# A change to a kernel

A Trainium2 kernel in raw Bass for eight cores. Each change is traced through the code before it is run; then its result is given, and at the end why.

## The inputs

From the reference program:

~~~python
kernel_name = 'mk_prb_d1_jaxref_1024_6d8bc7'
~~~

The reference program's inputs, by name, type and shape, before any split over the cores:

~~~text
L0_attn_x: float32 [8, 4096, 1024]
L0_attn_Wq: float32 [1024, 1024]
L0_attn_Wk: float32 [1024, 1024]
L0_attn_Wv: float32 [1024, 1024]
L0_attn_Wf: float32 [1024, 256]
L0_attn_g_norm_w: float32 [256]
L0_attn_Wo: float32 [1024, 1024]
L0_ffn_W_r: float32 [1024, 1024]
L0_ffn_W_k: float32 [1024, 1024]
L0_ffn_W_v: float32 [1024, 1024]
L0_ffn_mu_r: float32 [1024]
L0_ffn_mu_k: float32 [1024]
~~~

## The kernel

This version passes the check below. Parts that the changes do not touch are left out, as marked.

~~~python
import contextlib
import numpy as np
import ml_dtypes
import concourse.bass as bass
import concourse.mybir as mybir
from concourse.bass_utils import run_bass_kernel_spmd
F32 = mybir.dt.float32
BF16 = mybir.dt.bfloat16
AF = mybir.ActivationFunctionType
ALU = mybir.AluOpType
# ... lines 11 to 21 stand in the diff
    "v_pt",
    "v_PtT",
# ... lines 24 to 33 left out
    "v_Sp",
# ... lines 35 to 60 stand in the diff
            order += [(kind, 4 * s + g) for g in range(4)]
        order += [("v", 4 * s), ("v", 4 * s + 1), ("v", 4 * s + 2), ("kf", 4 * s)]
# ... lines 63 to 66 left out
    for kind in ("q", "k", "v", "kf"):
        order += [(kind, 4 * s + g) for g in range(4)]
    order += [("wo", p + g) for g in range(4)]
    for kind in ("r", "vf"):
# ... lines 71 to 75 left out
    def wait_ge(self, sem, value):
        if value > self.seen.get(sem, 0):
            self.seen[sem] = value
            self.engine.wait_ge(sem, value)
def build_program(T=4096):
    nc = bass.Bass("TRN2", target_bir_lowering=False, dynamic_dma_scratch_size=4096)
    NCH = T // 128
    NS = T // 256
    x_d = nc.dram_tensor("x", [T, 1024], F32, kind="ExternalInput").ap()
    w_d = {nm: nc.dram_tensor(nm, [1024, 1024], F32, kind="ExternalInput").ap()
           for nm in ("wq", "wk", "wv", "wo", "wrt", "wkt", "wvt")}
    w_d["wf"] = nc.dram_tensor("wf", [1024, 256], F32, kind="ExternalInput").ap()
# ... lines 88 to 90 left out
    identb_d = nc.dram_tensor("identb", [128, 128], BF16, kind="ExternalInput").ap()
# ... lines 92 to 96 left out
    with es:
# ... lines 98 to 101 left out
        w_sb = {nm: sb(nm + "_sb", [128, 8192], BF16)
                for nm in ("wq", "wk", "wv", "wo", "wrt", "wkt", "wvt")}
        w_sb["wf"] = sb("wf_sb", [128, 2048], BF16)
        identb = sb("identb_sb", [128, 128], BF16)
# ... lines 106 to 113 left out
        xnT3 = [t[:].rearrange("p (i t) -> p i t", i=8) for t in xnT]
        xr = sb("xr", [128, 2048], BF16)
        xk = sb("xk", [128, 2048], BF16)
# ... lines 117 to 121 left out
        xb = [sb("xb0", [128, 1024], F32), sb("xb1", [128, 1024], F32)]
        F_sb = [sb("F0", [128, 1024], F32), sb("F1", [128, 1024], F32)]
        t_r = sb("t_r", [128, 2048], F32)
        krelu = [sb("krelu0", [128, 512], BF16), sb("krelu1", [128, 512], BF16)]
# ... lines 126 to 135 left out
        kT = sb("kT", [128, 2048], BF16)
# ... lines 137 to 146 left out
        o_bf = [sb("o_bf0", [128, 1024], BF16), sb("o_bf1", [128, 1024], BF16)]
        oT = [sb("oT0", [128, 1024], BF16), sb("oT1", [128, 1024], BF16)]
# ... lines 149 to 161 left out
        pA = ps("pA", [128, 512])
        pL = ps("pL", [128, 512])
        pO = [ps("pO0", [128, 512]), ps("pO1", [128, 512])]
        pT = ps("pT", [128, 1024], BF16)
        S = {n: es.enter_context(nc.semaphore(n)) for n in SEMS}
        blk = es.enter_context(nc.Block())
        ORDER = dense_order(NS)
        PLACE = {kg: n for n, kg in enumerate(ORDER)}
# ... lines 170 to 175 stand in the diff
            return k_buf[:, a:a + n] if s else oT[a // 1024][:, a % 1024:a % 1024 + n]
        def r_cols(s, g):
            return t_r[:, g * 512:g * 512 + 512] if s else xb[g // 2][:, g % 2 * 512:g % 2 * 512 + 512]
# ... lines 179 to 185 stand in the diff
            else:
# ... lines 187 to 192 left out
            return v_sb if s else xn_bf
# ... lines 194 to 202 stand in the diff
        def _(e):
# ... lines 204 to 211 stand in the diff
                e.dma_start(out=x_of(c), in_=x_d[c * 128:(c + 1) * 128, :]).then_inc(
                    S["d_y%d" % j if s == 1 else "d_x%d" % j], 16)
            def last_gates(s):
                w.wait_ge(S["s_lam"], s + 1)
# ... lines 216 to 224 left out
            def store(c):
                w.wait_ge(S["v_wo"], 2 * c + 2)
                e.dma_start(out=out_d[c * 128:(c + 1) * 128, :], in_=F_of(c)[:]).then_inc(
                    S["d_out%d" % (c % 2)], 16)
# ... lines 229 to 236 stand in the diff
            def out_by_feature(c):
# ... lines 238 to 245 stand in the diff
            load_x(1)
            e.dma_start(out=identb[:], in_=identb_d).then_inc(S["d_id"], 16)
            for csrc, cdst in [(mur_d, mur), (muk_d, muk), (mask4_d, mask4),
                               (utri_d, utri), (gnw_d.partition_broadcast(128), gn)]:
                e.dma_start(out=cdst[:], in_=csrc).then_inc(S["d_const"], 16)
            load_x(2)
            load_x(3)
            def keys_by_token(s):
                w.wait_ge(S["s_k"], 4 * s + 4)
                w.wait_ge(S["t_hk"], 2 * s)
# ... lines 256 to 281 stand in the diff
            w.wait_ge(S["d_out1"], 16 * NS)
        @blk.gpsimd
        def _(e):
            w = Waits(e)
            def load_w(nm):
                e.dma_start(out=w_sb[nm][:].rearrange("p (i c) -> p i c", i=8),
                            in_=w_d[nm].rearrange("(i p) c -> p i c", p=128)).then_inc(S["d_" + nm], 16)
# ... lines 289 to 301 left out
            def square(s, g):
                n = 4 * s + g
                w.wait_ge(S["s_kf"], n + 1)
                w.wait_ge(S["t_vf"], 4 * s)
                w.wait_ge(S["t_r"], 8)
                e.tensor_tensor(out=kact[:, g * 512:(g + 1) * 512], in0=krelu[n % 2][:],
# ... lines 308 to 316 stand in the diff
                            in_=w_d[nm].rearrange("(i p) c -> p i c", p=128)[:, :, half]
                            ).then_inc(S["d_%s%d" % (nm, h2)], 16)
# ... lines 319 to 328 stand in the diff
            for s in range(NS):
                if 1 < s < NS - 1:
                    normalize(s + 1)
                for g in range(4):
# ... lines 333 to 340 stand in the diff
            def free_bank(kind, i):
                n = PLACE[kind, i]
                if n >= 3:
                    before, i3 = ORDER[n - 3]
                    w.wait_ge(S[EVAC[before]], COUNT[before, i3])
# ... lines 346 to 354 left out
            def by_token(kind, i, h2, wt, src, ready=None):
                free_bank(kind, i)
                bank = bank_of(kind, i)
                for d in range(8):
                    if ready is not None:
                        w.wait_ge(ready[0], ready[1] + d // 2 + 1)
                    m = e.matmul(out=bank[:], lhsT=src(d),
                                 rhs=wt[:, d * 1024 + h2 * 512:d * 1024 + h2 * 512 + 512],
                                 start=(d == 0), stop=(d == 7))
# ... lines 364 to 384 stand in the diff
            def kf(s, g):
                w.wait_ge(S["d_wkt"], 16)
# ... lines 387 to 402 stand in the diff
                if s != 1:
# ... lines 404 to 411 left out
            def decays(s):
                w.wait_ge(S["s_e"], s + 1)
                w.wait_ge(S["v_hilo"], s + 1)
                if s == 1:
                    w.wait_ge(S["v_lg"], 2)
                e.matmul(out=pL[:], lhsT=utri[:], rhs=l_hi[:], start=True, stop=False)
# ... lines 418 to 424 stand in the diff
                    w.wait_ge(S["v_am"], c)
# ... lines 426 to 429 left out
                                     rhs=q_cols(s, o, 128), start=(ii == 0), stop=(ii == 1))
# ... lines 431 to 437 stand in the diff
                                    identity=identb[:])
                m.then_inc(S["t_ST"], 1)
            def logits(c):
# ... lines 441 to 457 left out
# ... lines 458 to 468 stand in the diff
# ... lines 469 to 472 left out
                m.then_inc(S["t_hk"], 1)
# ... lines 474 to 479 left out
                m.then_inc(S["t_hv"], 1)
            def weights_by_slot(c):
                s, j = c // 2, c % 2
# ... lines 483 to 488 stand in the diff
                m.then_inc(S["t_PtT"], 1)
            def token_weights(c):
                s, j = c // 2, c % 2
                w.wait_ge(S["v_PtT"], 2 * c + 2)
# ... lines 493 to 502 left out
            def read_out(c):
# ... lines 504 to 511 left out
                for h in range(4):
# ... lines 513 to 518 left out
                    if h % 2 == 1:
                        m.then_inc(S["t_o"], 1)
# ... lines 521 to 539 stand in the diff
# ... lines 540 to 544 left out
# ... lines 545 to 612 stand in the diff
                updates(c0 - 1)
# ... lines 614 to 690 left out
# ... lines 691 to 699 stand in the diff
# ... lines 700 to 705 left out
            def norm_stats(s):
# ... lines 707 to 716 left out
# ... lines 717 to 722 stand in the diff
                w.wait_ge(S["t_PtT"], c - 1)
                e.tensor_tensor(out=Pt[j][:], in0=sm_e[j], in1=lam[:, j * 256:(j + 1) * 256],
                                op=ALU.mult).then_inc(S["v_pt"], 1)
            def weights_by_slot(c):
                j = c % 2
                w.wait_ge(S["t_PtT"], c + 1)
# ... lines 729 to 734 left out
            def mask_b(c):
                w.wait_ge(S["t_B"], c + 1)
                w.wait_ge(S["t_o"], 2 * c)
                e.scalar_tensor_tensor(out=Bm[:], in0=pA[:], scalar=-1.0, in1=mask4[:],
                                       op0=ALU.mult, op1=ALU.mult).then_inc(S["v_bm"], 1)
# ... lines 740 to 749 left out
            def key_decay(c):
# ... lines 751 to 772 left out
            def value_state_bf(c):
# ... lines 774 to 777 left out
                for n in (0, 1):
                    half = slice(n * 256, (n + 1) * 256)
# ... lines 780 to 782 left out
            def weight_sums(c):
                j = c % 2
                w.wait_ge(S["s_sme"], c + 1)
                seq(e.reduce_sum(out=ssm[:, 4 * j:4 * j + 4],
                                 in_=sm_e[j].rearrange("p (h m) -> p h m", h=4), axis=AX))
                after()
                e.reciprocal(out=rs[:, 4 * j:4 * j + 4], in_=ssm[:, 4 * j:4 * j + 4]).then_inc(S["v_rs"], 1)
            def mean_squares(s, cols=slice(0, 8)):
                w.wait_ge(S["v_rs"], 2 * s + cols.stop // 4)
                seq(e.tensor_tensor(out=v2[:, cols], in0=rs[:, cols], in1=rs[:, cols], op=ALU.mult))
                after()
                w.wait_ge(S["s_ssq"], 8 * s + cols.stop)
                w.wait_ge(S["s_rms"], rms_before(s))
                e.tensor_tensor(out=v3[:, cols], in0=ssq[:, cols], in1=v2[:, cols], op=ALU.mult
                                ).then_inc(S["v_v3"], 1)
            def out_scale(s, cols=slice(0, 8)):
                w.wait_ge(S["s_rms"], rms_before(s) + 1 + cols.start // 4)
                w.wait_ge(S["v_osc"], 8 * s)
                seq(e.tensor_tensor(out=osc[:, cols], in0=rstd[:, cols], in1=rs[:, cols], op=ALU.mult))
                after()
            def normalize_out(c):
                j = c % 2
                for h in range(4):
                    hs = slice(h * 256, (h + 1) * 256)
                    e.scalar_tensor_tensor(out=o_bf[j][:, hs], in0=o_bf[j][:, hs],
# ... lines 808 to 814 stand in the diff
                w.wait_ge(S["s_ssq"], min(8 * s, 8))
# ... lines 816 to 819 left out
            def mix_r(s, tiles):
                w.wait_ge(S["t_r"], 4 * s)
                for i in tiles:
                    b = i * 256
                    m = e.scalar_tensor_tensor(out=xr[:, b:b + 256], in0=xk[:, b:b + 256],
                                               scalar=mur[:, i:i + 1], in1=xnT3[s % 2][:, i, 15:271],
# ... lines 826 to 832 stand in the diff
                    seq(e.tensor_tensor(out=o_bf[n][:].rearrange("p (i t) -> p i t", i=4),
# ... lines 834 to 836 left out
                for i in range(8):
                    b = i % 4 * 256
# ... lines 839 to 848 stand in the diff
# ... lines 849 to 870 left out
            def slots_by_slot(s):
                w.wait_ge(S["t_ST"], s + 1)
                w.wait_ge(S["t_B"], 2 * s)
                e.tensor_copy(out=ST[:], in_=pT[:, 0:512]).then_inc(S["v_ST"], 1)
            def logits(c):
# ... lines 876 to 878 left out
                w.wait_ge(S["s_lam"], s + 1)
# ... lines 880 to 883 left out
                e.reduce_max(out=negmax[:, j:j + 1], in_=sm_lg, axis=AX, negate=True
# ... lines 885 to 894 stand in the diff
                                       in1=bank_of("vf", n)[:], op0=ALU.add, op1=ALU.mult
                                       ).then_inc(S["v_vf"], 1)
            def add_attention(c, h2):
# ... lines 898 to 912 stand in the diff
            seq(e.memset(xnT3[0][:, :, 15], 0.0))
# ... lines 914 to 920 stand in the diff
# ... lines 921 to 926 left out
# ... lines 927 to 985 stand in the diff
# ... lines 986 to 1065 left out
            out_scale(s, first)
# ... lines 1067 to 1075 stand in the diff
                add_attention(c, 0)
                add_attention(c, 1)
        @blk.scalar
        def _(e):
# ... lines 1080 to 1086 left out
            def norm_rstd(s):
# ... lines 1088 to 1093 left out
                e.activation(out=lnr[:], in_=lnr[:], func=AF.Exp, scale=-0.5).then_inc(S["s_rstd"], 1)
            def q(s, g):
                w.wait_ge(S["t_q"], COUNT["q", 4 * s + g])
                if s > 1:
                    w.wait_ge(S["t_lg"], 2 * s)
# ... lines 1099 to 1119 stand in the diff
                e.copy(out=v_of(s)[:, g * 512:(g + 1) * 512], in_=bank_of("v", 4 * s + g)[:]
                       ).then_inc(S["s_v"], 1)
            def kf(s, g):
                n = 4 * s + g
                w.wait_ge(S["t_kf"], n + 1)
# ... lines 1125 to 1132 stand in the diff
                    w.wait_ge(S["v_mixk"], 18)
# ... lines 1134 to 1143 left out
            def decays(s):
                w.wait_ge(S["t_d"], s + 1)
                w.wait_ge(S["v_pt"], 2 * s)
                w.wait_ge(S["d_row"], 16 * s)
                seq(e.activation(out=lam[:], in_=pL[:], func=AF.Exp))
                e.activation(out=linv[:], in_=pL[:], func=AF.Exp, scale=-1.0).then_inc(S["s_lam"], 1)
            def softmax_exp(c):
                j = c % 2
                w.wait_ge(S["v_max"], c + 1)
                w.wait_ge(S["v_pt"], c - 1)
                w.wait_ge(S["v_hilo"], 2)
                w.wait_ge(S["s_gate"], 2)
                e.activation(out=sm_e[j], in_=sm_lg, func=AF.Exp, bias=negmax[:, j:j + 1]
# ... lines 1157 to 1163 stand in the diff
                    w.wait_ge(S["t_o"], 2 * c + half + 1)
                    e.copy(out=o_bf[j][:, half * 512:(half + 1) * 512], in_=pO[half][:]
                           ).then_inc(S["s_ocp"], 1)
            def squares(c):
                s, j = c // 2, c % 2
# ... lines 1169 to 1185 stand in the diff
                        scratch = k_buf[:, hs]
                    e.activation(out=scratch, in_=o_bf[j][:, hs], func=AF.Square,
                                 accum_out=ssq[:, 4 * j + h:4 * j + h + 1]).then_inc(S["s_ssq"], 1)
            def out_rstd(s, cols=slice(0, 8)):
                w.wait_ge(S["v_v3"], rms_before(s) + 1 + cols.start // 4)
                w.wait_ge(S["v_osc"], 8 * s)
                seq(e.activation(out=rstd[:, cols], in_=v3[:, cols], func=AF.Ln, scale=1.0 / 256.0,
                                 bias=c_eps[:, 0:1]))
# ... lines 1194 to 1208 stand in the diff
            q(0, 0)
# ... lines 1210 to 1213 left out
# ... lines 1214 to 1261 stand in the diff
# ... lines 1262 to 1287 left out
            s, c0, c1 = NS - 1, NCH - 2, NCH - 1
# ... lines 1289 to 1313 left out
            r(s, 2)
# ... lines 1315 to 1320 stand in the diff
    x = np.ascontiguousarray(np.asarray(inputs["L0_attn_x"], dtype=f32))
# ... lines 1322 to 1351 left out
~~~

## The check

Each version is built for the chip and then run in the instruction-level simulator with its race detector on. The run must end, and the outputs must be finite and agree with the reference within bounds. A version can fail by a data race, a semaphore race, a deadlock, NaN or inf, wrong values, a read of memory that it has not written, or a refusal by the build. The simulator fills memory that was never written with NaN and refuses most reads of bytes that still belong to an earlier tile.

## Change 1, to the kernel above

~~~diff
--- before.py
+++ after.py
@@ -11,11 +11,13 @@
 AX = mybir.AxisListType.X
 EPS = 1e-5
 SCALE = 0.0625
+ROOT_HALF = 0.5 ** 0.5
 SEMS = (
-    "d_id", "d_const", "d_x0", "d_x1", "d_y0", "d_y1", "d_F0", "d_F1", "d_out0", "d_out1",
+    "d_id", "d_const", "d_x0", "d_x1", "d_y0", "d_y1", "d_F0", "d_F1", "d_F2", "d_F3", "d_out0", "d_out1",
     "d_row", "d_lbc", "d_letc", "d_kT", "d_xT0", "d_xT1", "d_oT0", "d_oT1",
-    "d_wq0", "d_wq1", "d_wk", "d_wrt", "d_wf", "d_wv", "d_wkt", "d_wvt0", "d_wvt1", "d_wo",
+    "d_wq0", "d_wq1", "d_wk0", "d_wk1", "d_wrt0", "d_wrt1", "d_wf", "d_wv0", "d_wv1", "d_wkt", "d_wvt0", "d_wvt1", "d_wo",
     "v_seq",
+    "v_xT",
     "v_init",
     "v_ln",
     "v_mixr", "v_mixk",
@@ -35,26 +37,26 @@
     "v_ST",
     "v_lg",
     "v_max",
-    "v_wvt",
     "v_vf",
     "v_wo",
     "s_seq", "s_rstd", "s_q", "s_k", "s_r", "s_v", "s_kf", "s_ocp", "s_ssq", "s_rms",
-    "s_e", "s_l", "s_lam", "s_gate", "s_sme", "s_xT",
-    "g_xn", "g_kact",
+    "s_e", "s_l", "s_lam", "s_gate", "s_sme", "s_xT", "s_oT", "s_lT",
+    "g_xn", "g_kact", "g_x",
     "t_q", "t_k", "t_r", "t_v", "t_kf", "t_vf", "t_wo", "t_f", "t_d",
-    "t_A", "t_ST", "t_lg", "t_hk", "t_hv", "t_PtT", "t_B", "t_o", "t_xT",
+    "t_A", "t_ST", "t_lg", "t_hk", "t_hv", "t_PtT", "t_B", "t_o", "t_xT", "t_oT", "t_lT",
 )
 EVAC = {"q": "s_q", "k": "s_k", "r": "s_r", "v": "s_v", "kf": "s_kf", "vf": "v_vf", "wo": "v_wo"}
 def dense_order(ns):
-    order = [("q", g) for g in (0, 1, 4, 5, 2, 3, 6, 7)]
-    for kind in ("k", "r"):
-        order += [(kind, g) for g in range(8)]
-    order += [("v", g) for g in range(4)]
+    order = []
+    for kind in ("q", "k"):
+        order += [(kind, g) for g in (0, 1, 4, 5, 2, 3, 6, 7)]
+    for kind in ("v", "r"):
+        order += [(kind, g) for g in (0, 2, 4, 6, 1, 3, 5, 7)]
     order += [("kf", g) for g in range(4)]
-    order += [("vf", g) for g in range(4)]
-    order += [("v", 4), ("v", 5), ("kf", 4), ("v", 6), ("kf", 5), ("v", 7), ("kf", 6), ("kf", 7)]
+    order += [("vf", g) for g in (0, 2, 1, 3)]
+    for kind in ("kf", "vf"):
+        order += [(kind, 4 + g) for g in range(4)]
     order += [("wo", g) for g in range(4)]
-    order += [("vf", 4 + g) for g in range(4)]
     for s in range(2, ns - 1):
         p = 4 * (s - 1)
         for kind in ("q", "k", "r"):
@@ -170,6 +172,8 @@
         COUNT = {kg: sum(1 for o in ORDER[:n + 1] if o[0] == kg[0]) for n, kg in enumerate(ORDER)}
         q_first = F_sb[1][:].bitcast(BF16)
         t_e1 = o_bf[1][:].bitcast(F32)
+        xk_second = F_sb[0][:].bitcast(BF16)
+        x_third = xr[:].bitcast(F32)
         def q_cols(s, a, n):
             return q_buf[:, a:a + n] if s else q_first[:, a:a + n]
         def k_cols(s, a, n):
@@ -179,7 +183,9 @@
         def x_of(c):
             if c // 2 == 1:
                 return t_r[:, c % 2 * 1024:c % 2 * 1024 + 1024]
-            return F_sb[c % 2][:] if c // 2 == 2 else xb[c % 2][:]
+            if c // 2 == 2:
+                return F_sb[1][:] if c % 2 else x_third
+            return xb[c % 2][:]
         def wait_x(w, s, j):
             if s == 1:
                 w.wait_ge(S["d_y%d" % j], 16)
@@ -194,9 +200,11 @@
         def xr_of(s):
             return kact if s == 1 else xr
         def xk_of(s):
-            return xr if s == 1 else xk
+            return xk_second if s == 1 else xk
         def rms_before(s):
             return s + (s > 0)
+        def bank_T(n):
+            return pA[:].bitcast(BF16) if n % 2 else pT[:]
         def bank_of(kind, i):
             return pD[PLACE[kind, i] % 3]
         @blk.sync
@@ -204,8 +212,12 @@
             w = Waits(e)
             def load_x(c):
                 s, j = c // 2, c % 2
-                if s == 2:
-                    w.wait_ge(S["t_lg"], 2 * j)
+                if c == 4:
+                    w.wait_ge(S["d_wvt0"], 16)
+                    w.wait_ge(S["t_r"], 8)
+                if c == 5:
+                    w.wait_ge(S["d_wvt1"], 16)
+                    w.wait_ge(S["t_lg"], 2)
                 if s > 2:
                     w.wait_ge(S["d_out%d" % j], 16)
                     w.wait_ge(S["g_xn"], c - 1)
@@ -229,8 +241,9 @@
             def tokens_by_feature(c):
                 s, j = c // 2, c % 2
                 w.wait_ge(S["g_xn"], c + 1)
-                w.wait_ge(S["t_v"], 4 * (s - 1))
+                w.wait_ge(S["t_v"], 8 if s == 2 else 4 * (s - 1))
                 w.wait_ge(S["t_f"], s - 1)
+                w.wait_ge(S["s_ssq"], 8)
                 w.wait_ge(S["v_mixk"], 9 * (s - 1))
                 e.dma_start_transpose(out=xnT3[s % 2][:, :, 16 + j * 128:144 + j * 128],
                                       in_=xn_bf[:, j * 1024:(j + 1) * 1024]).then_inc(S["d_xT%d" % j], 16)
@@ -238,8 +251,6 @@
                 j = c % 2
                 w.wait_ge(S["v_osc"], 4 * c + 4)
                 w.wait_ge(S["t_wo"], 2 * (c - 1))
-                w.wait_ge(S["t_A"], 2)
-                w.wait_ge(S["t_xT"], 6)
                 e.dma_start_transpose(out=oT[j][:].rearrange("p (i t) -> p i t", i=8), in_=o_bf[j][:]
                                       ).then_inc(S["d_oT%d" % j], 16)
             load_x(0)
@@ -256,26 +267,29 @@
                 e.dma_start_transpose(out=kT[:].rearrange("p (n f) -> p n f", n=16), in_=k_buf[:]
                                       ).then_inc(S["d_kT"], 16)
             last_gates(0)
-            load_x(4)
-            load_x(5)
-            for s in range(1, NS):
+            last_gates(1)
+            for c in (4, 5):
+                load_x(c)
+            for c in (4, 5):
+                tokens_by_feature(c)
+            for c in (0, 1):
+                store(c)
+            for c in (6, 7):
+                load_x(c)
+            for s in range(2, NS):
                 keys_by_token(s)
                 out_by_feature(2 * s - 2)
                 out_by_feature(2 * s - 1)
                 if s < NS - 1:
                     tokens_by_feature(2 * s + 2)
                     tokens_by_feature(2 * s + 3)
-                if 1 < s < NS - 2:
+                if s < NS - 2:
                     load_x(2 * s + 4)
                     load_x(2 * s + 5)
                 last_gates(s)
                 store(2 * s - 2)
                 store(2 * s - 1)
-                if s == 1:
-                    load_x(6)
-                    load_x(7)
             out_by_feature(2 * NS - 2)
-            out_by_feature(2 * NS - 1)
             store(2 * NS - 2)
             store(2 * NS - 1)
             w.wait_ge(S["d_out0"], 16 * NS)
@@ -308,9 +322,14 @@
                                 in1=krelu[n % 2][:], op=ALU.mult).then_inc(S["g_kact"], 1)
             def add_x(c):
                 j = c % 2
-                w.wait_ge(S["v_vf"], 2 * c + 2)
+                w.wait_ge(S["v_vf"], max(COUNT["vf", 2 * c], COUNT["vf", 2 * c + 1]))
                 e.dma_start(out=F_of(c)[:], in_=x_d[c * 128:(c + 1) * 128, :], accum_op=ALU.add
-                            ).then_inc(S["d_F%d" % j], 16)
+                            ).then_inc(S["d_F%d" % (c % 4)], 16)
+            def last_x(g):
+                j, half = g // 2, slice(g % 2 * 512, g % 2 * 512 + 512)
+                w.wait_ge(S["v_vf"], COUNT["vf", 4 * (NS - 1) + g])
+                e.tensor_tensor(out=F_sb[j][:, half], in0=xb[j][:, half], in1=F_sb[j][:, half],
+                                op=ALU.add).then_inc(S["g_x"], 1)
             def load_half(nm, h2):
                 half = slice(h2 * 512, (h2 + 1) * 512)
                 e.dma_start(out=w_sb[nm][:].rearrange("p (i c) -> p i c", i=8)[:, :, half],
@@ -319,10 +338,14 @@
             load_half("wq", 0)
             load_half("wq", 1)
             normalize(0)
-            load_w("wk")
+            load_half("wk", 0)
             normalize(1)
-            for nm in ("wrt", "wf", "wv", "wkt"):
-                load_w(nm)
+            load_half("wk", 1)
+            load_w("wf")
+            for nm in ("wv", "wrt"):
+                load_half(nm, 0)
+                load_half(nm, 1)
+            load_w("wkt")
             load_half("wvt", 0)
             load_half("wvt", 1)
             load_w("wo")
@@ -333,8 +356,11 @@
                     square(s, g)
                 if s == 1:
                     normalize(2)
-                add_x(2 * s)
-                add_x(2 * s + 1)
+                if s < NS - 1:
+                    add_x(2 * s)
+                    add_x(2 * s + 1)
+            for g in range(4):
+                last_x(g)
         @blk.tensor
         def _(e):
             w = Waits(e)
@@ -364,21 +390,22 @@
                 m.then_inc(S["t_" + kind], 1)
             def q(s, g):
                 w.wait_ge(S["d_wq%d" % (g // 2)], 16)
-                w.wait_ge(S["s_xT"], min(2 * s + 2, 4))
+                w.wait_ge(S["s_xT"], min(s + 1, 2))
+                w.wait_ge(S["v_xT"], min(s + 1, 2))
                 w.wait_ge(S["d_xT0"], 16 * (s - 1))
                 w.wait_ge(S["d_xT1"], 16 * (s - 1))
                 by_feature("q", s, g, w_sb["wq"], lambda d: xnT3[s % 2][:, d, 16:272])
             def k(s, g):
-                w.wait_ge(S["d_wk"], 16)
+                w.wait_ge(S["d_wk%d" % (g // 2)], 16)
                 by_feature("k", s, g, w_sb["wk"], lambda d: xnT3[s % 2][:, d, 16:272])
             def r(s, g):
-                w.wait_ge(S["d_wrt"], 16)
+                w.wait_ge(S["d_wrt%d" % (g % 2)], 16)
                 w.wait_ge(S["v_mixr"], 8 * s + 8)
                 j = g // 2
                 by_token("r", 4 * s + g, g % 2, w_sb["wrt"],
                          lambda d: xr_of(s)[:, d * 256 + j * 128:d * 256 + j * 128 + 128])
             def v(s, g):
-                w.wait_ge(S["d_wv"], 16)
+                w.wait_ge(S["d_wv%d" % (g % 2)], 16)
                 j = g // 2
                 by_token("v", 4 * s + g, g % 2, w_sb["wv"],
                          lambda d: xnT3[s % 2][:, d, 16 + j * 128:144 + j * 128])
@@ -387,16 +414,27 @@
                 w.wait_ge(S["v_mixk"], 9 * s + 8)
                 by_feature("kf", s, g, w_sb["wkt"], lambda d: xk_of(s)[:, d * 256:(d + 1) * 256])
             def vf(s, g):
-                w.wait_ge(S["v_wvt"], 2 * (g % 2) + 2)
+                w.wait_ge(S["d_wvt%d" % (g % 2)], 16)
                 j = g // 2
                 by_token("vf", 4 * s + g, g % 2, w_sb["wvt"],
                          lambda d: kact[:, d * 256 + j * 128:d * 256 + j * 128 + 128],
                          ready=(S["g_kact"], 4 * s))
             def wo(c, h2):
                 w.wait_ge(S["d_wo"], 16)
-                w.wait_ge(S["d_oT%d" % (c % 2)], 16 * (c // 2 + 1))
+                w.wait_ge(S["s_oT"], min(c + 1, 2))
+                w.wait_ge(S["d_oT%d" % (c % 2)], 16 * (c // 2 - (c == NCH - 1)))
+                if c == NCH - 1:
+                    w.wait_ge(S["s_lT"], 2)
                 by_token("wo", 2 * c + h2, h2, w_sb["wo"],
                          lambda d: oT[c % 2][:, d * 128:(d + 1) * 128])
+            def last_out(n):
+                w.wait_ge(S["v_osc"], 4 * NCH - 2 + 2 * n)
+                w.wait_ge(S["v_PtT"], 2 * NCH)
+                w.wait_ge(S["v_bm"], NCH)
+                for i in range(4 * n, 4 * n + 4):
+                    m = e.transpose(out=bank_T(n)[:, i * 128:(i + 1) * 128],
+                                    in_=o_bf[1][:, i * 128:(i + 1) * 128], identity=identb[:])
+                m.then_inc(S["t_lT"], 1)
             def gates(s):
                 w.wait_ge(S["d_wf"], 16)
                 bank = pO[0] if s == 1 else pL
@@ -418,7 +456,8 @@
                 e.matmul(out=pL[:], lhsT=utri[:], rhs=l_lo[:], start=False, stop=True).then_inc(S["t_d"], 1)
             def scores(c):
                 s, j = c // 2, c % 2
-                w.wait_ge(S["s_k"], 4 * s + 4)
+                w.wait_ge(S["s_k"], COUNT["k", 4 * s + 3])
+                w.wait_ge(S["s_xT"], 4)
                 if j == 0:
                     w.wait_ge(S["v_bm"], c)
                 else:
@@ -431,7 +470,8 @@
                 m.then_inc(S["t_A"], 1)
             def slots_by_slot(s):
                 w.wait_ge(S["v_PtT"], 4 * s)
-                w.wait_ge(S["s_xT"], 6)
+                w.wait_ge(S["s_xT"], 4)
+                w.wait_ge(S["s_oT"], min(s, 2))
                 w.wait_ge(S["v_Sp"], s + 1)
                 for n in range(4):
                     m = e.transpose(out=pT[:, n * 128:(n + 1) * 128], in_=Sp[:, n * 128:(n + 1) * 128],
@@ -458,11 +498,11 @@
                 m.then_inc(S["t_lg"], 1)
             def updates(c):
                 s, j = c // 2, c % 2
-                w.wait_ge(S["s_xT"], 6)
+                w.wait_ge(S["s_xT"], min(4 + 2 * s, 6))
                 w.wait_ge(S["s_e"], 2)
-                w.wait_ge(S["d_kT"], 16 * s)
+                w.wait_ge(S["d_kT"], 16 * (s - 1))
                 w.wait_ge(S["v_Sp"], s + 1)
-                w.wait_ge(S["s_v"], 4 * s + 2 * j + 2)
+                w.wait_ge(S["s_v"], COUNT["v", 4 * s + 2 * j + 1])
                 w.wait_ge(S["s_ocp"], 2 * c)
                 for h in range(4):
                     for ii in (0, 1):
@@ -483,6 +523,8 @@
                 w.wait_ge(S["v_pt"], c + 1)
                 w.wait_ge(S["v_ST"], s + 1)
                 w.wait_ge(S["v_PtT"], 2 * c)
+                if c > 2:
+                    w.wait_ge(S["s_oT"], 2)
                 for n in (0, 1):
                     m = e.transpose(out=pT[:, n * 128:(n + 1) * 128], in_=Pt[j][:, n * 128:(n + 1) * 128],
                                     identity=identb[:])
@@ -521,19 +563,36 @@
             def first_tokens(c):
                 w.wait_ge(S["d_id"], 16)
                 w.wait_ge(S["g_xn"], c + 1)
-                w.wait_ge(S["s_xT"], c)
+                w.wait_ge(S["v_xT" if c % 2 else "s_xT"], c // 2)
                 for i in range(8):
-                    m = e.transpose(out=pT[:, i * 128:(i + 1) * 128],
+                    m = e.transpose(out=bank_T(c)[:, i * 128:(i + 1) * 128],
                                     in_=xn_bf[:, c % 2 * 1024 + i * 128:c % 2 * 1024 + i * 128 + 128],
                                     identity=identb[:])
                 m.then_inc(S["t_xT"], 1)
             def first_keys(n):
-                w.wait_ge(S["s_k"], 2 * n + 2)
+                w.wait_ge(S["s_k"], COUNT["k", 2 * n + 1])
+                w.wait_ge(S["s_xT"], 2)
+                w.wait_ge(S["v_xT"], 2)
+                for i in range(8):
+                    m = e.transpose(out=bank_T(n)[:, i * 128:(i + 1) * 128],
+                                    in_=k_cols(0, n * 1024 + i * 128, 128), identity=identb[:])
+                m.then_inc(S["t_xT"], 1)
+            def second_keys(n):
+                w.wait_ge(S["s_k"], 8)
+                w.wait_ge(S["v_PtT"], 4)
                 w.wait_ge(S["s_xT"], 4 + n)
                 for i in range(8):
                     m = e.transpose(out=pT[:, i * 128:(i + 1) * 128],
-                                    in_=k_cols(0, n * 1024 + i * 128, 128), identity=identb[:])
+                                    in_=k_cols(1, n * 1024 + i * 128, 128), identity=identb[:])
                 m.then_inc(S["t_xT"], 1)
+            def first_out(c):
+                w.wait_ge(S["v_osc"], 4 * c + 4)
+                w.wait_ge(S["s_xT"], 6)
+                w.wait_ge(S["v_PtT"], 4 + 2 * c)
+                for i in range(8):
+                    m = e.transpose(out=pT[:, i * 128:(i + 1) * 128],
+                                    in_=o_bf[c][:, i * 128:(i + 1) * 128], identity=identb[:])
+                m.then_inc(S["t_oT"], 1)
             first_tokens(0)
             first_tokens(1)
             q(0, 0)
@@ -545,68 +604,77 @@
             for s in (0, 1):
                 q(s, 2)
                 q(s, 3)
-            for g in range(4):
-                k(0, g)
+            for s in (0, 1):
+                k(s, 0)
+                k(s, 1)
+            k(0, 2)
+            k(0, 3)
             first_keys(0)
-            k(1, 0)
+            k(1, 2)
             first_keys(1)
-            for g in (1, 2, 3):
-                k(1, g)
-            for s in (0, 1):
-                for g in range(4):
-                    r(s, g)
             gates(0)
+            k(1, 3)
+            gates(1)
             scores(0)
-            gates(1)
-            for g in range(4):
-                v(0, g)
+            v(0, 0)
+            scores(1)
+            v(0, 2)
             decays(0)
-            scores(1)
+            v(1, 0)
+            v(1, 2)
             slots_by_slot(0)
+            v(0, 1)
+            logits(0)
+            v(0, 3)
+            updates(0)
+            v(1, 1)
+            weights_by_slot(0)
+            v(1, 3)
+            r(0, 0)
+            token_weights(0)
+            r(0, 2)
+            read_out(0)
+            logits(1)
+            r(1, 0)
+            r(1, 2)
+            updates(1)
+            weights_by_slot(1)
+            r(0, 1)
+            decays(1)
+            r(0, 3)
+            token_weights(1)
+            second_keys(0)
+            r(1, 1)
+            r(1, 3)
+            read_out(1)
+            second_keys(1)
+            scores(2)
             kf(0, 0)
             kf(0, 1)
-            logits(0)
-            updates(0)
+            scores(3)
+            first_out(0)
             kf(0, 2)
+            slots_by_slot(1)
             kf(0, 3)
-            weights_by_slot(0)
-            vf(0, 0)
-            token_weights(0)
-            vf(0, 1)
-            read_out(0)
-            logits(1)
-            vf(0, 2)
-            vf(0, 3)
-            decays(1)
-            updates(1)
-            weights_by_slot(1)
-            v(1, 0)
-            token_weights(1)
-            v(1, 1)
-            scores(2)
-            kf(1, 0)
-            read_out(1)
-            v(1, 2)
-            scores(3)
-            kf(1, 1)
-            v(1, 3)
-            slots_by_slot(1)
-            kf(1, 2)
-            kf(1, 3)
             logits(2)
             updates(2)
-            wo(0, 0)
-            wo(0, 1)
+            vf(0, 0)
+            vf(0, 2)
             weights_by_slot(2)
-            wo(1, 0)
-            wo(1, 1)
-            vf(1, 0)
+            vf(0, 1)
+            vf(0, 3)
             token_weights(2)
-            vf(1, 1)
+            kf(1, 0)
             read_out(2)
+            first_out(1)
             logits(3)
-            vf(1, 2)
-            vf(1, 3)
+            for g in (1, 2, 3):
+                kf(1, g)
+            for g in range(4):
+                vf(1, g)
+            for c in (0, 1):
+                wo(c, 0)
+                wo(c, 1)
             for s in range(2, NS - 1):
                 c0, c1 = 2 * s, 2 * s + 1
                 q(s, 0)
@@ -691,9 +759,12 @@
             r(s, 3)
             for g in range(4):
                 vf(s, g)
-            for c in (c0, c1):
-                wo(c, 0)
-                wo(c, 1)
+            wo(c0, 0)
+            last_out(0)
+            last_out(1)
+            wo(c0, 1)
+            wo(c1, 0)
+            wo(c1, 1)
         @blk.vector
         def _(e):
             w = Waits(e)
@@ -717,6 +788,10 @@
                 after()
                 e.tensor_scalar_mul(out=negm[:], in0=mv[:].rearrange("p (j n) -> p j n", j=2)[:, :, 0],
                                     scalar1=-1.0).then_inc(S["v_ln"], 1)
+            def first_tokens(s):
+                w.wait_ge(S["t_xT"], 2 * s + 2)
+                e.tensor_copy(out=xnT3[s][:, :, 144:272],
+                              in_=bank_T(1).rearrange("p (i t) -> p i t", i=8)).then_inc(S["v_xT"], 1)
             def weights(c):
                 s, j = c // 2, c % 2
                 w.wait_ge(S["s_sme"], c + 1)
@@ -808,7 +883,8 @@
                                            scalar=osc[:, 4 * j + h:4 * j + h + 1], in1=gn[:],
                                            op0=ALU.mult, op1=ALU.mult).then_inc(S["v_osc"], 1)
             def mix_difference(s):
-                w.wait_ge(S["s_xT"], min(2 * s + 2, 4))
+                w.wait_ge(S["s_xT"], min(s + 1, 2))
+                w.wait_ge(S["v_xT"], min(s + 1, 2))
                 w.wait_ge(S["d_xT0"], 16 * (s - 1))
                 w.wait_ge(S["d_xT1"], 16 * (s - 1))
                 w.wait_ge(S["t_kf"], 4 * s)
@@ -826,7 +902,8 @@
                                                op0=ALU.mult, op1=ALU.add)
                     m.then_inc(S["v_mixr"], 1)
             def mix_second():
-                w.wait_ge(S["s_xT"], 4)
+                w.wait_ge(S["s_xT"], 2)
+                w.wait_ge(S["v_xT"], 2)
                 w.wait_ge(S["v_mixk"], 9)
                 for n in (0, 1):
                     t = slice(4 * n, 4 * n + 4)
@@ -839,10 +916,9 @@
                     e.scalar_tensor_tensor(out=kact[:, i * 256:i * 256 + 256], in0=o_bf[i // 4][:, b:b + 256],
                                            scalar=mur[:, i:i + 1], in1=xnT3[1][:, i, 15:271],
                                            op0=ALU.mult, op1=ALU.add).then_inc(S["v_mixr"], 1)
-                w.wait_ge(S["t_r"], 4)
                 for i in range(8):
                     b = i % 4 * 256
-                    e.scalar_tensor_tensor(out=xr[:, i * 256:i * 256 + 256], in0=o_bf[i // 4][:, b:b + 256],
+                    e.scalar_tensor_tensor(out=xk_second[:, i * 256:i * 256 + 256], in0=o_bf[i // 4][:, b:b + 256],
                                            scalar=muk[:, i:i + 1], in1=xnT3[1][:, i, 15:271],
                                            op0=ALU.mult, op1=ALU.add).then_inc(S["v_mixk"], 1)
                 e.tensor_copy(out=xnT3[0][:, :, 15], in_=xnT3[1][:, :, 271]).then_inc(S["v_mixk"], 1)
@@ -885,10 +961,11 @@
                              ).then_inc(S["v_max"], 1)
             def gated_ffn(s, g):
                 n = 4 * s + g
-                w.wait_ge(S["t_vf"], n + 1)
-                w.wait_ge(S["s_r"], n + 1)
+                w.wait_ge(S["t_vf"], COUNT["vf", n])
+                w.wait_ge(S["s_r"], COUNT["r", n])
                 if s == 1:
-                    w.wait_ge(S["g_xn"], 6)
+                    w.wait_ge(S["t_kf"], 8)
+                    w.wait_ge(S["g_xn"], 4 + g // 2 * 2)
                 else:
                     w.wait_ge(S["d_out%d" % (g // 2)], 16 * s)
                 e.scalar_tensor_tensor(out=F_of(2 * s + g // 2)[:, g % 2 * 512:g % 2 * 512 + 512], in0=r_cols(s, g), scalar=1.0,
@@ -898,15 +975,12 @@
                 j = c % 2
                 f = F_of(c)[:, h2 * 512:(h2 + 1) * 512]
                 w.wait_ge(S["t_wo"], 2 * c + h2 + 1)
-                w.wait_ge(S["d_F%d" % j], 16 * (c // 2 + 1))
+                if c < NCH - 2:
+                    w.wait_ge(S["d_F%d" % (c % 4)], 16 * (c // 4 + 1))
+                else:
+                    w.wait_ge(S["g_x"], 2 * j + h2 + 1)
                 e.tensor_tensor(out=f, in0=bank_of("wo", 2 * c + h2)[:], in1=f, op=ALU.add
                                 ).then_inc(S["v_wo"], 1)
-            def halve_wvt(h2):
-                w.wait_ge(S["d_wvt%d" % h2], 16)
-                for n in (0, 1):
-                    t = w_sb["wvt"][:].rearrange("p (i c) -> p i c", i=8)[
-                        :, n * 4:n * 4 + 4, h2 * 512:(h2 + 1) * 512]
-                    e.tensor_scalar_mul(out=t, in0=t, scalar1=0.5).then_inc(S["v_wvt"], 1)
             for t, val in ((c_eps, EPS), (c_one, 1.0), (letc, 0.0), (G, 0.0), (Gv, 0.0), (Hbf, 0.0),
                            (Hv, 0.0), (PtTz[0], 0.0), (PtTz[1], 0.0)):
                 seq(e.memset(t[:], val))
@@ -914,7 +988,9 @@
             after()
             e.memset(krelu[0][:], 0.0).then_inc(S["v_init"], 1)
             norm_stats(0)
+            first_tokens(0)
             norm_stats(1)
+            first_tokens(1)
             w.wait_ge(S["d_const"], 16 * 5)
             first, last = slice(0, 4), slice(4, 8)
             mix_difference(0)
@@ -927,59 +1003,54 @@
             slots(0)
             split_log(1)
             slots_by_slot(0)
-            halve_wvt(0)
             logits(0)
             key_state(0)
             weights(0)
             value_state(0)
             weights_by_slot(0)
-            halve_wvt(1)
-            gated_ffn(0, 0)
+            key_decay(0)
             mask_b(0)
-            key_decay(0)
-            gated_ffn(0, 1)
             logits(1)
             value_state_bf(0)
-            gated_ffn(0, 2)
+            weight_sums(0)
             weights(1)
-            weight_sums(0)
-            weight_sums(1)
-            gated_ffn(0, 3)
-            mean_squares(0, first)
-            weights_by_slot(1)
             key_state(1)
             value_state(1)
-            mask_b(1)
+            weights_by_slot(1)
+            mean_squares(0, first)
             key_decay(1)
             slots(1)
+            mask_b(1)
+            out_scale(0, first)
+            normalize_out(0)
+            value_state_bf(1)
             mask_a(2)
-            value_state_bf(1)
+            weight_sums(1)
             mask_a(3)
             slots_by_slot(1)
-            out_scale(0, first)
-            normalize_out(0)
-            norm_stats(2)
+            mean_squares(0, last)
+            out_scale(0, last)
+            normalize_out(1)
             logits(2)
             key_state(2)
-            mean_squares(0, last)
             weights(2)
             value_state(2)
-            out_scale(0, last)
-            normalize_out(1)
             weights_by_slot(2)
-            add_attention(0, 0)
-            add_attention(0, 1)
-            add_attention(1, 0)
-            add_attention(1, 1)
-            gated_ffn(1, 0)
+            gated_ffn(0, 0)
+            key_decay(2)
+            gated_ffn(0, 2)
             mask_b(2)
-            key_decay(2)
-            gated_ffn(1, 1)
+            gated_ffn(0, 1)
+            gated_ffn(0, 3)
             logits(3)
             value_state_bf(2)
-            gated_ffn(1, 2)
-            gated_ffn(1, 3)
             weight_sums(2)
+            norm_stats(2)
+            for g in range(4):
+                gated_ffn(1, g)
+            for c in (0, 1):
+                add_attention(c, 0)
+                add_attention(c, 1)
             for s in range(2, NS - 1):
                 c0, c1 = 2 * s, 2 * s + 1
                 weights(c0 - 1)
@@ -1067,9 +1138,9 @@
             normalize_out(c0)
             mean_squares(s, last)
             gated_ffn(s, 0)
-            gated_ffn(s, 1)
             out_scale(s, last)
             normalize_out(c1)
+            gated_ffn(s, 1)
             gated_ffn(s, 2)
             gated_ffn(s, 3)
             for c in (c0, c1):
@@ -1099,21 +1170,22 @@
                 e.activation(out=q_cols(s, g * 512, 512), in_=bank_of("q", 4 * s + g)[:],
                              func=AF.Silu).then_inc(S["s_q"], 1)
             def k(s, g):
-                w.wait_ge(S["t_k"], 4 * s + g + 1)
+                w.wait_ge(S["t_k"], COUNT["k", 4 * s + g])
                 if s > 1:
                     w.wait_ge(S["t_A"], 2 * s)
-                    w.wait_ge(S["d_kT"], 16 * (s - 1))
+                    w.wait_ge(S["t_xT"], 8)
+                    w.wait_ge(S["d_kT"], 16 * (s - 2))
                 e.activation(out=k_cols(s, g * 512, 512), in_=bank_of("k", 4 * s + g)[:],
                              func=AF.Silu).then_inc(S["s_k"], 1)
             def r(s, g):
-                w.wait_ge(S["t_r"], 4 * s + g + 1)
+                w.wait_ge(S["t_r"], COUNT["r", 4 * s + g])
                 w.wait_ge(S["g_xn"], 4)
                 if s > 1:
                     w.wait_ge(S["v_vf"], 4 * s)
                 e.activation(out=r_cols(s, g), in_=bank_of("r", 4 * s + g)[:],
                              func=AF.Tanh, scale=0.5).then_inc(S["s_r"], 1)
             def v(s, g):
-                w.wait_ge(S["t_v"], 4 * s + g + 1)
+                w.wait_ge(S["t_v"], COUNT["v", 4 * s + g])
                 w.wait_ge(S["t_xT"], 4)
                 if s > 1:
                     w.wait_ge(S["t_o"], 4 * s)
@@ -1125,8 +1197,8 @@
                 w.wait_ge(S["g_kact"], n - 1)
                 if s > 1:
                     w.wait_ge(S["s_ssq"], 8 * s)
-                e.activation(out=krelu[n % 2][:], in_=bank_of("kf", n)[:], func=AF.Relu
-                             ).then_inc(S["s_kf"], 1)
+                e.activation(out=krelu[n % 2][:], in_=bank_of("kf", n)[:], func=AF.Relu,
+                             scale=ROOT_HALF).then_inc(S["s_kf"], 1)
             def gate_log(s):
                 w.wait_ge(S["t_f"], s + 1)
                 if s == 1:
@@ -1157,7 +1229,9 @@
                              ).then_inc(S["s_sme"], 1)
             def read_out(c):
                 j = c % 2
-                w.wait_ge(S["d_oT%d" % j], 16 * (c // 2))
+                if c // 2 == 1:
+                    w.wait_ge(S["t_oT"], c - 1)
+                w.wait_ge(S["d_oT%d" % j], 16 * (c // 2 - 1))
                 w.wait_ge(S["v_mixk"], 18)
                 w.wait_ge(S["v_Sp"], c + 1 if c < 2 else 2)
                 for half in (0, 1):
@@ -1169,17 +1243,18 @@
                 w.wait_ge(S["s_ocp"], 2 * c + 2)
                 w.wait_ge(S["v_v3"], rms_before(s))
                 if s == 0:
-                    w.wait_ge(S["t_kf"], 4)
+                    w.wait_ge(S["t_v"], 8)
+                    w.wait_ge(S["t_f"], 1)
                 elif s < NS - 1:
                     w.wait_ge(S["g_kact"], 4 * s + 4)
                 else:
                     w.wait_ge(S["t_A"], NCH)
-                    w.wait_ge(S["d_kT"], 16 * (NS - 1))
+                    w.wait_ge(S["d_kT"], 16 * (NS - 2))
                 w.wait_ge(S["s_ssq"], 4 * c)
                 for h in range(4):
                     hs = slice(h * 256, (h + 1) * 256)
                     if s == 0:
-                        scratch = xk[:, hs]
+                        scratch = xnT3[0][:, h, 16:272]
                     elif s < NS - 1:
                         scratch = krelu[h // 2][:, h % 2 * 256:h % 2 * 256 + 256]
                     else:
@@ -1194,15 +1269,28 @@
                 after()
                 e.activation(out=rstd[:, cols], in_=rstd[:, cols], func=AF.Exp, scale=-0.5
                              ).then_inc(S["s_rms"], 1)
+            def last_out(n):
+                half = slice(n * 512, n * 512 + 512)
+                w.wait_ge(S["t_lT"], n + 1)
+                w.wait_ge(S["t_wo"], 2 * (NCH - 2))
+                e.copy(out=oT[1][:, half], in_=bank_T(n)[:, half]).then_inc(S["s_lT"], 1)
             def first_keys(n):
                 w.wait_ge(S["t_xT"], 5 + n)
+                e.copy(out=kT[:, n * 1024:(n + 1) * 1024], in_=bank_T(n)).then_inc(S["s_xT"], 1)
+            def second_keys(n):
+                w.wait_ge(S["t_xT"], 7 + n)
+                w.wait_ge(S["t_hk"], 2)
                 e.copy(out=kT[:, n * 1024:(n + 1) * 1024], in_=pT[:]).then_inc(S["s_xT"], 1)
+            def first_out(c):
+                w.wait_ge(S["t_oT"], c + 1)
+                w.wait_ge(S["t_A"], 2)
+                w.wait_ge(S["t_xT"], 6)
+                e.copy(out=oT[c][:], in_=pT[:]).then_inc(S["s_oT"], 1)
             def first_tokens(s):
-                for c in (2 * s, 2 * s + 1):
-                    w.wait_ge(S["t_xT"], c + 1)
-                    w.wait_ge(S["v_init"], 1)
-                    e.copy(out=xnT3[s][:, :, 16 + c % 2 * 128:144 + c % 2 * 128],
-                           in_=pT[:].rearrange("p (i t) -> p i t", i=8)).then_inc(S["s_xT"], 1)
+                w.wait_ge(S["t_xT"], 2 * s + 1)
+                w.wait_ge(S["v_init"], 1)
+                e.copy(out=xnT3[s][:, :, 16:144],
+                       in_=bank_T(0).rearrange("p (i t) -> p i t", i=8)).then_inc(S["s_xT"], 1)
             norm_rstd(0)
             first_tokens(0)
             norm_rstd(1)
@@ -1214,48 +1302,59 @@
             for s in (0, 1):
                 q(s, 2)
                 q(s, 3)
-            for g in range(4):
-                k(0, g)
+            for s in (0, 1):
+                k(s, 0)
+                k(s, 1)
+            k(0, 2)
+            k(0, 3)
             first_keys(0)
-            k(1, 0)
+            k(1, 2)
             first_keys(1)
-            for g in (1, 2, 3):
-                k(1, g)
-            for s in (0, 1):
-                for g in range(4):
-                    r(s, g)
             gate_log(0)
+            k(1, 3)
+            gate_log(1)
             v(0, 0)
+            v(0, 2)
+            decays(0)
+            v(1, 0)
+            v(1, 2)
             v(0, 1)
-            gate_log(1)
-            v(0, 2)
             v(0, 3)
-            decays(0)
+            softmax_exp(0)
+            v(1, 1)
+            v(1, 3)
+            r(0, 0)
+            r(0, 2)
+            read_out(0)
+            softmax_exp(1)
+            r(1, 0)
+            squares(0)
+            r(1, 2)
+            r(0, 1)
+            decays(1)
+            out_rstd(0, slice(0, 4))
+            r(0, 3)
+            second_keys(0)
+            r(1, 1)
+            r(1, 3)
+            read_out(1)
+            second_keys(1)
+            squares(1)
             kf(0, 0)
             kf(0, 1)
-            softmax_exp(0)
+            first_out(0)
+            out_rstd(0, slice(4, 8))
             kf(0, 2)
             kf(0, 3)
-            read_out(0)
-            softmax_exp(1)
-            squares(0)
-            decays(1)
-            out_rstd(0, slice(0, 4))
-            v(1, 0)
-            v(1, 1)
+            softmax_exp(2)
             kf(1, 0)
-            read_out(1)
-            v(1, 2)
-            squares(1)
+            read_out(2)
+            first_out(1)
             kf(1, 1)
-            v(1, 3)
+            softmax_exp(3)
             kf(1, 2)
             kf(1, 3)
             norm_rstd(2)
-            softmax_exp(2)
-            out_rstd(0, slice(4, 8))
-            read_out(2)
-            softmax_exp(3)
             squares(2)
             for s in range(2, NS - 1):
                 c0, c1 = 2 * s, 2 * s + 1
@@ -1315,6 +1414,8 @@
             squares(c1)
             r(s, 3)
             out_rstd(s, slice(4, 8))
+            last_out(0)
+            last_out(1)
     return nc
 def _prep_inputs(inputs):
     f32 = np.float32
~~~

### Trace

1. Hunks in order.
- Names: `ROOT_HALF`; semaphores `d_F2/3`, halves for `wk`, `wrt`, `wv`, plus `v_xT`, `s_oT`, `s_lT`, `g_x`, `t_oT`, `t_lT`; `v_wvt` goes.
- `dense_order`: new rotation of the three `pD` banks.
- Aliases: `xk_second` on `F_sb[0]`, `x_third` on `xr`; `x_of`, `xk_of`; `bank_T` = `pT`, or `pA` as bf16.
- Sync: `load_x(4/5)`, `tokens_by_feature`, `out_by_feature`, reordered prologue, last transpose removed.
- Pool: `add_x` counts, `last_x`, half loads.
- PE: waits, `last_out`, `second_keys`, `first_out`, new prologue.
- Vector: `first_tokens`, `mix_second`, `gated_ffn`, `add_attention`, no `halve_wvt`, new order.
- Scalar: COUNT waits, Relu scale, scratch in `xnT3[0]`, new evacuations, new order.

2. Does PE emission match `ORDER`? k runs (0,0),(0,1),(1,0),(1,1),(0,2),(0,3),(1,2),(1,3), which is 0,1,4,5,2,3,6,7. v and r run 0,2,4,6,1,3,5,7. Then kf 0-3, vf 0,2,1,3, kf 4-7, vf 4-7, wo 0-3. All match. Scalar evacuates k, v, r, kf in those orders, and Vector runs `gated_ffn` 0,2,1,3. `free_bank` uses COUNT, so the rotation holds.

3. Do the counts follow? `updates(0)` needs v0 and v1: COUNT of v1 is 5, covering v0. `updates(1)`: v3 gives 6. `first_keys(0)`: k1 gives 2; `first_keys(1)`: k3 gives 6. `add_x(0)`: max of vf0 = 1 and vf1 = 3; `add_x(1)`: 4. `gated_ffn` waits on `COUNT["r", n]`. These are the needed values.

4. Scaling: Relu(√0.5·z) squared is half of relu², replacing the halved `wvt`; `vf` now waits on `d_wvt%d`. A float scale is legal for ScalarE.

5. Bank `pA` as bf16: 512 fp32 becomes 1024 bf16, one bank. `first_tokens(3)` waits `v_xT` 1, after Vector's read. `first_keys(1)` waits `v_xT` 2. `scores` waits `s_xT` 4: two token copies plus two key copies. Transposes write bf16 from bf16. Vector and Scalar write separate halves of `xnT3`, and q and `mix_difference` wait for both.

6. Bank `pT`: `second_keys(0)` waits `v_PtT` 4 and `s_xT` 4, and `second_keys(1)` waits 5. `first_out(0)` waits `s_xT` 6; `slots_by_slot(1)` waits `s_oT` 1; `weights_by_slot(2)` waits `v_ST` 2; `first_out(1)` waits `v_PtT` 6; the next use, c = 3, waits `s_oT` 2. Each write has its evacuation before it, also as the Trainium skill's PSUM page requires by bank.

7. `kT`: scalar `second_keys` waits `t_hk` 2, after `updates(1)`. `updates(2)` waits `s_xT` 6. Transposing DMAs begin at s = 2, so `d_kT` 16*(s-1) for `updates` is 16 at s = 2. Scalar k(2) replaces it with `t_xT` 8. At the end, s = 2..15 gives 14 DMAs = 224 = 16*(NS-2).

8. `oT`: `first_out` copies wait `t_A` 2 and `t_xT` 6, since `oT` held the first keys. wo(2) waits `d_oT0` 16, first posted for c = 2. c = 30 waits 240, fifteen DMAs; c = 31 waits 224, from c = 3..29. Scalar `read_out(4)` waits 16 on `d_oT0`. These agree.

9. `xk_second` in `F_sb[0]`: written by `mix_second`, read by kf(1) after `v_mixk` 17, and overwritten by `gated_ffn(1, 0)` after `w.wait_ge(S["t_kf"], 8)`. `x_third` in `xr`: `load_x(4)` waits `t_r` 8, the last reader of `xr` being r(0). `mix_r(2)` comes after the transposes, which need `g_xn`. `F_sb[1]`: `t_lg` 2 before the load, `g_xn` 6 before `gated_ffn(1, 2)`. `F_of` is left out; the `r_cols` and `d_out` waits fit xb for the first pair.

10. `squares(0)` writes `xnT3[0]` columns 16:272. PE readers are closed by `t_v` 8 and `t_f` 1. Is Vector's mixing closed? Scalar passed `v_mixk` 18 in `read_out(0)`. The later DMA into it waits `s_ssq` 8, both squares.

11. Deadlock walk. Scalar `gate_log(1)` waits `v_mixk` 18; `mix_second` lost its `t_r` 4 wait, so late r does not block it. `first_out(0)` needs `normalize_out(0)`, which needs `out_rstd` first, ahead of it. Vector `slots_by_slot(1)` needs PE past kf(0,2), whose bank wants r7; scalar has evacuated it. `out_rstd` last needs `mean_squares(0, last)`, which follows that, while PE needs no later scalar step. PE vf3 needs vf0 evacuated; kf4 needs vf2, placed before `mask_b(2)`; kf5 needs vf1, after it, and PE has issued `token_weights(2)` by then. Pool `square(1,0)` waits behind `add_x(1)`, `v_vf` 4, which Vector reaches before `logits(3)`. `gated_ffn(1,2)` wants `g_xn` 6: `norm_stats(2)` precedes it, and scalar `norm_rstd(2)` follows kf(1,3), which needs `g_kact` 6. No cycle shows.

12. Sync: `last_gates(1)` now comes before the loads and no longer behind `out_by_feature(1)`, which waited `v_osc` 8. Can it overwrite the first segment's end gates while `key_decay(1)` reads them? The printed wait is `s_lam` 2, which on Vector follows nothing later than `v_pt` 2. The rest of `last_gates` is left out, so its own reader waits are not visible; this stays open. Sync then reaches `store(0)` after the transposes; `load_x(6)` waits `d_out0` 16.

13. Vector swaps `key_decay` ahead of `mask_b`, and `slots(1)` ahead of `mask_b(1)`. The bodies of `key_decay` and `slots` are hidden. `slots(1)` follows `value_state(1)`; nothing printed makes either depend on that mask.

14. Tail: `last_out(0)` waits `v_osc` 126, i.e. two heads of c = 31, exactly the first 512 columns of `o_bf[1]`; `last_out(1)` waits 128. Both wait `v_PtT` 64 and `v_bm` 32, freeing `pT` and `pA`. The scalar copy waits `t_wo` 60, after wo(29). wo(31) waits `s_lT` 2. wo(c0,0) needs vf1 evacuated, after `normalize_out(c1)`, which depends on scalar `out_rstd`, itself after r(s,3). No loop.

15. `last_x`: xb keeps x for 30 and 31, loaded last at s = 13 and normalized on Pool earlier. Operands are SBUF, legal for GpSimd. `g_x` values 1..4 match 2j+h2+1. `d_F` with c%4: sixteen per four chunks, wait 16*(c//4+1), correct; c stops at 29.

16. `sm_e` reuse: `weight_sums(1)` runs before Vector `logits(3)`, whose `v_max` 4 gates `softmax_exp(3)`. It closes.

17. Forecast: a pass is most likely. The riskiest new access with printed closure is the `F_sb[0]` alias, closed by `w.wait_ge(S["t_kf"], 8)`. The remaining doubt is a race in `last_gates(1)`, whose waits are hidden; a deadlock in hidden Vector bodies ranks below it.

Verdict before the run: it passes the check (chance of passing: 77 in 100).

### Result

The version passed the check.

## Why change 1 passed

A near version failed with a semaphore race:

~~~text
SemaphoreRace: DVE (I-9099) waits for semaphore $106 d_F0 >= 16, which can be met by Pool (I-547) (incremented it to 16) and also by Pool (I-567) (incremented it to 32): on hardware the wait may pass after either.
~~~

From that version to this one (the hunks that bear on the fault; 7 others are left out):

~~~diff
--- before.py
+++ after.py
@@ -14,5 +14,5 @@
 ROOT_HALF = 0.5 ** 0.5
 SEMS = (
-    "d_id", "d_const", "d_x0", "d_x1", "d_y0", "d_y1", "d_F0", "d_F1", "d_out0", "d_out1",
+    "d_id", "d_const", "d_x0", "d_x1", "d_y0", "d_y1", "d_F0", "d_F1", "d_F2", "d_F3", "d_out0", "d_out1",
     "d_row", "d_lbc", "d_letc", "d_kT", "d_xT0", "d_xT1", "d_oT0", "d_oT1",
     "d_wq0", "d_wq1", "d_wk0", "d_wk1", "d_wrt0", "d_wrt1", "d_wf", "d_wv0", "d_wv1", "d_wkt", "d_wvt0", "d_wvt1", "d_wo",
@@ -326,5 +325,10 @@
                 w.wait_ge(S["v_vf"], max(COUNT["vf", 2 * c], COUNT["vf", 2 * c + 1]))
                 e.dma_start(out=F_of(c)[:], in_=x_d[c * 128:(c + 1) * 128, :], accum_op=ALU.add
-                            ).then_inc(S["d_F%d" % j], 16)
+                            ).then_inc(S["d_F%d" % (c % 4)], 16)
+            def last_x(g):
+                j, half = g // 2, slice(g % 2 * 512, g % 2 * 512 + 512)
+                w.wait_ge(S["v_vf"], COUNT["vf", 4 * (NS - 1) + g])
+                e.tensor_tensor(out=F_sb[j][:, half], in0=xb[j][:, half], in1=F_sb[j][:, half],
+                                op=ALU.add).then_inc(S["g_x"], 1)
             def load_half(nm, h2):
                 half = slice(h2 * 512, (h2 + 1) * 512)
@@ -956,5 +976,8 @@
                 f = F_of(c)[:, h2 * 512:(h2 + 1) * 512]
                 w.wait_ge(S["t_wo"], 2 * c + h2 + 1)
-                w.wait_ge(S["d_F%d" % j], 16 * (c // 2 + 1))
+                if c < NCH - 2:
+                    w.wait_ge(S["d_F%d" % (c % 4)], 16 * (c // 4 + 1))
+                else:
+                    w.wait_ge(S["g_x"], 2 * j + h2 + 1)
                 e.tensor_tensor(out=f, in0=bank_of("wo", 2 * c + h2)[:], in1=f, op=ALU.add
                                 ).then_inc(S["v_wo"], 1)
~~~

The weak place is the count that tells Vector that the added x has landed. Vector's prologue now runs `for g in range(4):` / `gated_ffn(1, g)` before `add_attention(0, 0)`. On Pool, `add_x(2)` waits only for `v_vf` 6, which `gated_ffn(1, 1)` supplies, so its DMA can finish before Vector waits for chunk 0.

With the near version's `"d_F%d" % j`, chunks 0 and 2 share `d_F0`: the wait for 16 can be met by 16 or by 32, as the message says of Pool (I-547) and (I-567). Those ids are likely `add_x(0)` and `add_x(2)`. The rule comes from the message; the Trainium skill's DMA page gives the same advice, one semaphore per in-flight slot.

Here `"d_F%d" % (c % 4)` puts chunk 2 on `d_F2`. The next user of `d_F0` is `add_x(4)`, which waits for `v_vf` 10; that comes from Vector's loop, after `add_attention(0, 0)`. The wait `16 * (c // 4 + 1)` matches.

The original kernel was protected by order: all four `add_attention` calls for chunks 0 and 1 stood before `gated_ffn(1, 0)`. Later loop trips are partly left out.

On a chip. No chip run of this version is shown, and a pass in the simulator leaves that open.

The trace in hindsight. The forecast was right, but no step closed the place where the near version failed. Step 15 says "sixteen per four chunks, wait 16*(c//4+1), correct". That arithmetic holds, yet it never asks whether `add_x(2)` can finish before Vector waits for chunk 0, which is what `c % 4` answers. The riskiest new access named in step 17 was the `F_sb[0]` alias, which `t_kf` 8 does close. Step 12's doubt over `last_gates(1)` is settled for the simulator only. Steps 9, 12 and 13 rested on left-out lines (`F_of`, the rest of `last_gates`, the Vector bodies), as did step 14's bank order for the last `wo`.

To carry over. When a change moves a consumer's wait later than the trigger of a following DMA on the same semaphore, check that the next increment is ordered after that wait or after the increments that the wait counts; matching totals does not show it.
